# A change to a kernel

A Trainium2 kernel in Tile. Each change is traced through the code before it is run; then its result is given, and at the end why.

## The kernel

This version passes the check below. Parts that the changes do not touch are left out, as marked.

~~~python
from contextlib import ExitStack
import concourse.bass as bass
import concourse.tile as tile
from concourse import mybir
from concourse.bass import ts
from concourse.masks import make_identity
from concourse._compat import with_exitstack
F32 = mybir.dt.float32
F32R = mybir.dt.float32r
BF16 = mybir.dt.bfloat16
I32 = mybir.dt.int32
AF = mybir.ActivationFunctionType
ALU = mybir.AluOpType
AX = mybir.AxisListType
PSUM = bass.MemoryType.PSUM
P = 128
EPS = 1e-5
NEG = -1e30
HD = 8
HB = 32
SHIFT = 96
EB = 256
@with_exitstack
def attn_moe_kernel(
    ctx: ExitStack,
    tc: tile.TileContext,
    x: bass.AP,
    wq: bass.AP,
    wk: bass.AP,
    wv: bass.AP,
    wo: bass.AP,
    b_out: bass.AP,
    wr: bass.AP,
    shared: bass.AP,
    routed: bass.AP,
    rope: bass.AP,
    out: bass.AP,
):
    nc = tc.nc
    B, T, D = x.shape
    KC = D // P
    TT = T // P
    NT = B * TT
    NH = D // HD
    NSEL = routed.shape[0] // P
    WR = routed.shape[1]
    I = WR // 3 // KC
    IC = I // P
    WS = shared.shape[1]
    IS = WS // 3 // KC
    ISC = IS // P
    G = 4
    NKV = NH // G
    NK = NKV * HD
    NC = NKV // G
    J = 3
    NS = -(-NKV // J)
    KR = SHIFT + 2 * J
    QSCALE = HD**-0.5
    FT = 4
    NTOK = NT * P
    ET = EB // P
    RW = 4
    NBLK = (2 * NTOK - NSEL) // EB + NSEL
    NFULL = 2 * NTOK // EB
    NLIKELY = NBLK - 2
    const = ctx.enter_context(tc.tile_pool(name="const", bufs=1))
    keep = ctx.enter_context(tc.tile_pool(name="keep", bufs=1))
    dram = ctx.enter_context(
        tc.tile_pool(name="dram", bufs=1, space=bass.MemoryType.DRAM)
    )
    small = ctx.enter_context(tc.tile_pool(name="small", bufs=4))
    shared_pool = ctx.enter_context(tc.tile_pool(name="shared", bufs=1))
    ps_mm = ctx.enter_context(tc.tile_pool(name="ps_mm", bufs=5, space=PSUM))
    ps_tp = ctx.enter_context(tc.tile_pool(name="ps_tp", bufs=2, space=PSUM))
    ps_av = ctx.enter_context(tc.tile_pool(name="ps_av", bufs=1, space=PSUM))
    early = ExitStack()
    aconst = early.enter_context(tc.tile_pool(name="aconst", bufs=1))
    work = early.enter_context(tc.tile_pool(name="work", bufs=2))
    xs = keep.tile([P, NT, D], F32, name="xs")
    records = keep.tile([P, NT, 2, RW], I32, name="records")
    rows = dram.tile([NTOK, D], F32, name="rows")
    NSLOT = NSEL * NTOK + (NBLK - NSEL) * EB
    NREG = -(-NSLOT // (16 * EB)) * 16
    slots = dram.tile([NREG * EB, RW], I32, name="slots")
    sums = dram.tile([NTOK + EB, D], F32, name="sums")
    ident = const.tile([P, P], F32, name="ident")
    make_identity(nc, ident)
    def load_x(b):
        nc.sync.dma_start(
            out=xs[:, ts(b, TT), :], in_=x[b].rearrange("(t p) d -> p t d", p=P)
        )
    load_x(0)
    wqkv = aconst.tile([P, KC, D + 2 * NK], F32, name="wqkv")
    for w, lo, n in ((wq, 0, D), (wk, D, NK), (wv, D + NK, NK)):
        nc.scalar.dma_start(
            out=wqkv[:, :, lo : lo + n], in_=w.rearrange("(k p) n -> p k n", p=P)
        )
    ropes = aconst.tile([P, 2, TT, HD], F32, name="ropes")
# ... lines 100 to 102 left out
    wo_sb = aconst.tile([P, KC, D], F32, name="wo_sb")
    nc.scalar.dma_start(out=wo_sb, in_=wo.rearrange("(k p) n -> p k n", p=P))
    bias = aconst.tile([P, D], F32, name="bias")
    nc.scalar.dma_start(out=bias, in_=b_out.partition_broadcast(P))
    wr_sb = const.tile([P, KC, NSEL], F32, name="wr_sb")
    nc.scalar.dma_start(out=wr_sb, in_=wr)
    mask = aconst.tile([P, P], BF16, name="mask")
    nc.gpsimd.memset(mask, 0.0)
    nc.gpsimd.affine_select(
        out=mask,
        in_=mask,
        pattern=[[-1, P]],
        compare_op=ALU.is_ge,
        fill=NEG,
        base=0,
        channel_multiplier=1,
    )
    ident_b = aconst.tile([P, P], BF16, name="ident_b")
    nc.vector.tensor_copy(ident_b, ident)
    ident_r = aconst.tile([P, P], F32R, name="ident_r")
    nc.vector.tensor_copy(ident_r, ident)
    place1 = aconst.tile([P, J, 1], F32, name="place1")
    nc.gpsimd.memset(place1[SHIFT:P], 1.0)
    for sign, base in ((1, 0), (-1, 1)):
        nc.gpsimd.affine_select(
            out=place1[SHIFT:P],
            in_=place1[SHIFT:P],
            pattern=[[-2 * sign, J], [0, 1]],
            compare_op=ALU.is_ge,
            fill=0.0,
            base=base,
            channel_multiplier=sign,
        )
    qAs, ksts, v_aug = {}, {}, {}
    def clear_operands(i):
        qAs[i] = aconst.tile([P, NS * G, T], F32R, name=f"qA_{i}")
        engine = nc.gpsimd if i > 0 else nc.vector
        engine.memset(qAs[i][:, (NS - 1) * G :, :].bitcast(F32), 0.0)
        t = ksts[i] = aconst.tile([P, NKV, T], F32R, name=f"kst_{i}")
        engine.memset(t[0:SHIFT].bitcast(F32), 0.0)
    def set_ones(i):
        t = ksts[i]
        for k0 in range(0, NKV, J):
            n = min(J, NKV - k0)
            nc.scalar.copy(
                t[SHIFT:P, k0 : k0 + n, :], place1[SHIFT:P, 0:n, :].to_broadcast([P - SHIFT, n, T])
            )
    def clear_values(i):
        for tt in range(TT):
            t = v_aug[i * TT + tt] = aconst.tile([P, NKV, 32], F32, name=f"v_aug{i}_{tt}")
            nc.gpsimd.memset(t, 0.0)
            nc.gpsimd.memset(t[:, :, HD : HD + 1], 1.0)
    half = const.tile([P, FT], F32, name="half")
    nc.gpsimd.memset(half, -0.5)
    ws_sb = const.tile([P, WS], F32, name="ws_sb")
    def set_up_router():
        nonlocal order, ones, before, upto, region0, fills, blocks, cum, unused
        order = const.tile([P, NSEL], F32, name="order")
        for e in range(NSEL):
            nc.gpsimd.memset(order[:, e : e + 1], float(NSEL - e))
        ones = const.tile([P, P], BF16, name="ones")
        before = const.tile([P, P], BF16, name="before")
        nc.gpsimd.memset(ones, 1.0)
        nc.gpsimd.affine_select(
            out=before,
            in_=ones,
            pattern=[[1, P]],
            compare_op=ALU.is_gt,
            fill=0.0,
            base=0,
            channel_multiplier=-1,
        )
        upto = const.tile([P, 2 * NSEL, 2 * NSEL], F32, name="upto")
        nc.gpsimd.memset(upto, 1.0)
        nc.gpsimd.affine_select(
            out=upto,
            in_=upto,
            pattern=[[1, 2 * NSEL], [-1, 2 * NSEL]],
            compare_op=ALU.is_ge,
            fill=0.0,
            base=0,
            channel_multiplier=0,
        )
        def counter(name, *pattern, base=0):
            sizes = [n for _, n in pattern]
            i = const.tile([P, *sizes], I32, name=f"{name}_i")
            nc.gpsimd.iota(i, pattern=[*map(list, pattern)], base=base, channel_multiplier=0)
            f = const.tile([P, *sizes], F32, name=name)
            nc.vector.tensor_copy(f, i)
            return f
        region0 = counter("region0", (NTOK, NSEL))
        fills = counter("fills", (-P, 2), (EB, NTOK // EB - 1), base=EB + P)
        blocks = counter("blocks", (1, NBLK - NSEL))
        cum = const.tile([P, NT + 1, NSEL], BF16, name="cum")
        nc.vector.memset(cum[:, 0, :], 0.0)
        unused = aconst.tile([NREG, EB, RW], I32, name="unused")
        nc.gpsimd.memset(unused, 0)
        nc.gpsimd.iota(
            unused[:, :, 1], pattern=[[1, EB]], base=NTOK, channel_multiplier=0
        )
        nc.gpsimd.memset(records, 0)
        nc.gpsimd.iota(
            records[:, :, :, 0], pattern=[[P, NT], [0, 2]], base=0, channel_multiplier=1
        )
        nc.gpsimd.iota(
            records[:, :, :, 1], pattern=[[1, NT], [0, 2]], base=0, channel_multiplier=NT
        )
    order = ones = before = upto = region0 = fills = blocks = cum = unused = None
    def moments(mv, i, src):
        st = small.tile([P, 6], F32, tag="st", name="st")
        nc.vector.bn_stats(st, src)
        nc.vector.bn_aggr(mv[:, i, :], st)
    def rstd(mv, n):
        r = small.tile([P, n], F32, tag=f"rstd{n}", name="r")
        nc.gpsimd.tensor_scalar(r, mv[:, :, 1], EPS, None, ALU.add)
        nc.gpsimd.tensor_tensor(r, r, half[:, 0:n], ALU.pow)
        return r
    def normed(dst, src, mv, r, i):
        nc.vector.tensor_scalar(
            dst, src, mv[:, i, 0:1], r[:, i : i + 1], ALU.subtract, ALU.mult
        )
    timeline = []
    def at(when, step, *args):
        timeline.append((when, len(timeline), step, args))
    held = {}
    def clear_slots():
        nc.scalar.dma_start(out=slots.rearrange("(p r) c -> p r c", r=EB), in_=unused)
    PIECES = 8
    def load_shared(i):
        some = ts(i, WS // PIECES)
        nc.scalar.dma_start(out=ws_sb[:, some], in_=shared[:, some])
    def norm1(b):
        mv = small.tile([P, TT, 2], F32, tag="mv1", name=f"mv1_{b}", bufs=2)
        for tt in range(TT):
            moments(mv, tt, xs[:, b * TT + tt, :])
        held["mv1", b] = mv, rstd(mv, TT)
    def normed1(b):
        mv, r = held.pop(("mv1", b))
        for tt in range(TT):
            xn = work.tile([P, D], F32, tag="xn", name=f"xn{b}_{tt}")
            normed(xn, xs[:, b * TT + tt, :], mv, r, tt)
            held["xn", b, tt] = xn
    def transposed(b, tt):
        xn = held.pop(("xn", b, tt))
        pt = ps_tp.tile([P, KC, P], F32, tag="tp", name=f"pxn{b}_{tt}")
        for k in range(KC):
            nc.tensor.transpose(pt[:, k, :], xn[:, ts(k, P)], ident)
        xnT = work.tile([P, KC, P], F32, tag="xnT", name=f"xnT{b}_{tt}")
        nc.scalar.copy(xnT, pt)
        held["xnT", b, tt] = xnT
    def copier(b):
        return nc.scalar.copy if b < 2 else nc.vector.tensor_copy
    NHK = (D + NK) // HD
    H2 = HD // 2
    def project(b, tt):
        xnT = held.pop(("xnT", b, tt))
        pq = ps_tp.tile([P, D + 2 * NK], F32, tag="tp", name=f"pq{b}_{tt}")
        for k in range(KC):
            nc.tensor.matmul(
                pq,
                lhsT=xnT[:, k, :],
# ... lines 264 to 266 left out
            )
        nc.scalar.copy(
            v_aug[b % 3 * TT + tt][:, :, 0:HD],
            pq[:, D + NK :].rearrange("p (h d) -> p h d", d=HD),
        )
        heads = pq[:, 0 : D + NK].rearrange("p (h d) -> p h d", d=HD)
        ra = work.tile([P, NHK, HD], F32, tag="ra", name=f"ra{b}_{tt}", bufs=1)
        rb = work.tile([P, NHK, HD], F32, tag="rb", name=f"rb{b}_{tt}", bufs=1)
        cos, sin = ropes[:, 0, tt, :], ropes[:, 1, tt, :]
        nc.vector.tensor_tensor(
            ra, heads, cos.unsqueeze(1).to_broadcast([P, NHK, HD]), ALU.mult
        )
        for to, of in ((0, H2), (H2, 0)):
            nc.vector.tensor_tensor(
                rb[:, :, to : to + H2],
                heads[:, :, of : of + H2],
                sin[:, to : to + H2].unsqueeze(1).to_broadcast([P, NHK, H2]),
                ALU.mult,
            )
        full = work.tile([P, NHK, HD], F32, tag="full", name=f"full{b}_{tt}")
        engine = nc.vector if b == 0 and tt > 0 else nc.gpsimd
        engine.tensor_tensor(full, ra, rb, ALU.add)
        qs = work.tile([P, NS * G, J * HB], F32R, tag="qs", name=f"qs{b}_{tt}")
        ks = work.tile([P, NKV * HB], F32R, tag="ks", name=f"ks{b}_{tt}")
        held["qs", b, tt] = full, qs, ks
    def split(b, tt, i):
        full, qs, ks = held["qs", b, tt]
        if i == 0:
            to = ks.rearrange("p (h b a d) -> p h b a d", b=2, a=2, d=HD)
            of = full[:, NH:, :].unsqueeze(2).to_broadcast([P, NKV, 2, HD])
            pairs = [(to[:, :, :, 0, :], to[:, :, :, 1, :], of)]
        else:
            c, b2 = divmod(i - 1, 2)
            n = heads_in(c)
            to = qs[:, ts(c, G), 0 : n * HB].rearrange(
                "p g (j a b d) -> p j g a b d", a=2, b=2, d=HD
            )
            of = full[:, c * J * G : (c * J + n) * G, :].rearrange(
                "p (j g) d -> p j g d", g=G
            )
            pairs = [(to[:, :, :, 0, b2, :], to[:, :, :, 1, b2, :], of)]
        engine = nc.vector if b == 0 and tt > 0 else nc.gpsimd
        for low, high, of in pairs:
            engine.tensor_copy(high, of)
            engine.tensor_tensor(low, of, high, ALU.subtract)
    def heads_in(c):
        return min(J, NKV - c * J)
    def keysT(b, tt):
        ks = held["qs", b, tt][2]
        if tt == 0:
            held["kA", b] = work.tile(
                [SHIFT, NS, T], F32R, tag="kA", name=f"kA{b}", bufs=1
            )
        kA = held["kA", b]
        pt = ps_tp.tile([P, NS, P], F32, tag="tp", name=f"pkT{b}_{tt}")
        for c in range(NS):
            n = heads_in(c) * HB
            nc.tensor.matmul(
                pt[0:n, c, :],
                lhsT=ks[:, c * SHIFT : c * SHIFT + n],
                rhs=ident_r,
                start=True,
                stop=True,
            )
        whole = NKV // J
        copied = copier(b - 1)
        copied(kA[:, 0:whole, ts(tt, P)], pt[0:SHIFT, 0:whole, :])
        if whole < NS:
            copied(kA[0:n, whole, ts(tt, P)], pt[0:n, whole, :])
    def keys_apart(b):
        kA, kst = held.pop(("kA", b)), ksts[b % 3]
        for j in range(J):
            n = len(range(j, NKV, J))
            part = slice(HB * j, HB * j + HB)
            nc.sync.dma_start(
                out=kst[part, j:NKV:J, :].bitcast(F32), in_=kA[part, 0:n, :].bitcast(F32)
            )
    def queriesT(b, tt, c):
        qs = held["qs", b, tt][1]
        n = heads_in(c) * HB
        pt = ps_tp.tile([P, G, P], F32, tag="tp", name=f"pqT{b}_{tt}_{c}")
        for g in range(G):
            nc.tensor.matmul(
                pt[0:n, g, :],
                lhsT=qs[:, c * G + g, 0:n],
                rhs=ident_r,
                start=True,
                stop=True,
            )
        nc.scalar.copy(qAs[b % 3][0:n, ts(c, G), ts(tt, P)], pt[0:n])
    def maxima_of(b, tt):
        width = (tt + 1) * P
        for c in range(NS):
            per = min(512 // width, heads_in(c))
            for k0 in range(0, heads_in(c), per):
                nk = min(per, heads_in(c) - k0)
                ng = 512 // (nk * width)
                for g0 in range(0, G, ng):
                    yield c, c * J + k0, nk, g0, ng
    def maxima(b, tt, c, k0, nk, g0, ng):
        qA, kst = qAs[b % 3], ksts[b % 3]
        if ("nmx", b, tt) not in held:
            held["nmx", b, tt] = small.tile(
                [P, NKV, G], F32, tag="nmx", name=f"nmx{b}_{tt}", bufs=2
            )
        nmx = held["nmx", b, tt]
        width = (tt + 1) * P
        sc = ps_mm.tile([P, ng, nk, width], F32, tag="mm", name="sc")
        for g in range(ng):
            nc.tensor.matmul(
                sc[:, g, :, :],
                lhsT=qA[0:SHIFT, c * G + g0 + g, ts(tt, P)],
                rhs=kst[0:SHIFT, k0 : k0 + nk, 0:width],
                start=True,
                stop=False,
            )
            nc.tensor.matmul(
                sc[:, g, :, width - P :],
                lhsT=ident_b,
                rhs=mask.unsqueeze(1).to_broadcast([P, nk, P]),
                start=False,
                stop=True,
            )
        nc.vector.tensor_reduce(
            nmx[:, k0 : k0 + nk, g0 : g0 + ng].rearrange("p k g -> p g k"),
            sc,
            AX.X,
            ALU.max,
            negate=True,
        )
    def split_shift(b, tt):
        nmx = held.pop(("nmx", b, tt))
        nhl = small.tile([P, NKV, 2, G], F32R, tag="nhl", name=f"nhl{b}_{tt}", bufs=2)
        nc.vector.tensor_copy(nhl[:, :, 1, :], nmx)
        nc.vector.tensor_tensor(nhl[:, :, 0, :], nmx, nhl[:, :, 1, :], ALU.subtract)
        held["nhl", b, tt] = nhl
    def shiftT(b, tt):
        nhl = held.pop(("nhl", b, tt))
        pm = ps_tp.tile([2 * NH, P], F32, tag="tp", name=f"pm{b}_{tt}")
        nc.tensor.matmul(
            pm,
            lhsT=nhl.rearrange("p k a g -> p (k a g)"),
            rhs=ident_r,
            start=True,
            stop=True,
        )
        nm = work.tile([2 * NH, P], F32R, tag="nm", name=f"nm{b}_{tt}")
        nc.vector.tensor_copy(nm, pm)
        for c in range(NS):
            n = 2 * heads_in(c)
            lo = c * J * 2 * G
            nc.sync.dma_start(
                out=qAs[b % 3][SHIFT : SHIFT + n, ts(c, G), ts(tt, P)].bitcast(F32),
                in_=nm[lo : lo + n * G, :].bitcast(F32),
            )
    def weights_of(b, kv, s, t):
        sc = ps_mm.tile([P, G, P], F32, tag="mm", name="scT")
        nc.tensor.matmul(
            sc,
            lhsT=ksts[b % 3][0:KR, kv, ts(s, P)],
            rhs=qAs[b % 3][0:KR, ts(kv // J, G), ts(t, P)],
            start=True,
            stop=True,
        )
        e = work.tile([P, G, P], F32, tag="ex", name="ex", bufs=EX)
        nc.scalar.activation(e, sc, AF.Exp, scale=QSCALE)
        if s == t:
            nc.gpsimd.affine_select(
                out=e,
                in_=e,
                pattern=[[0, G], [1, P]],
                compare_op=ALU.is_ge,
                fill=0.0,
                base=0,
                channel_multiplier=-1,
            )
        held["ex", b, kv, s, t] = e
    def values(b, c, s, t):
        if s == 0:
            held["av", b, c, t] = ps_av.tile([P, 512], F32, tag="av", name=f"av{b}_{c}_{t}")
        av = held["av", b, c, t]
        for j in range(G):
            e = held.pop(("ex", b, c * G + j, s, t))
            nc.tensor.matmul(
                av[32 * j : 32 * j + 32, :],
                lhsT=v_aug[b % 3 * TT + s][:, c * G + j, :],
                rhs=e.rearrange("p g t -> p (g t)"),
                start=(s == 0),
                stop=(s == t),
            )
        if s == t:
            avs = work.tile([P, 512], F32, tag="avs", name="avs")
            copier(b)(avs, held.pop(("av", b, c, t)))
            held["avs", b, c, t] = avs
    def softmaxed(b, c, t):
        avs = held.pop(("avs", b, c, t))
        if c == 0:
            held["cx", b, t] = work.tile([P, D], F32, tag="cx", name=f"cx{b}_{t}", bufs=4)
        cx = held["cx", b, t]
        pt = ps_tp.tile([P, G, G, 32], F32, tag="tp", name="pav")
        for g in range(G):
            nc.tensor.transpose(
                pt[:, g, :, :].rearrange("p j r -> p (j r)"), avs[:, ts(g, P)], ident
            )
        rs = small.tile([P, G, G], F32, tag="rs", name="rs")
        nc.vector.reciprocal(
            rs, pt[:, :, :, HD : HD + 1].rearrange("p g j x -> p g (j x)")
        )
        nc.vector.tensor_tensor(
            cx[:, ts(c, P)].rearrange("p (j g d) -> p g j d", j=G, g=G),
            pt[:, :, :, 0:HD],
            rs.unsqueeze(3).to_broadcast([P, G, G, HD]),
            ALU.mult,
        )
    def contextT(b, t):
        cx = held.pop(("cx", b, t))
        pt = ps_tp.tile([P, KC, P], F32, tag="tp", name=f"pcx{b}_{t}")
        for k in range(KC):
            nc.tensor.transpose(pt[:, k, :], cx[:, ts(k, P)], ident)
        cxT = work.tile([P, KC, P], F32, tag="cxT", name=f"cxT{b}_{t}")
        nc.scalar.copy(cxT, pt)
        held["cxT", b, t] = cxT
    def projected(b, t):
        cxT = held.pop(("cxT", b, t))
        py = ps_tp.tile([P, D], F32, tag="tp", name=f"py{b}_{t}")
        for k in range(KC):
            nc.tensor.matmul(
                py,
                lhsT=cxT[:, k, :],
# ... lines 496 to 499 left out
        if t == 0:
            held["y", b] = (
                work.tile([P, TT, D], F32, tag="y", name=f"y{b}", bufs=1),
                small.tile([P, TT, 2], F32, tag="mvy", name=f"mvy{b}", bufs=2),
# ... lines 504 to 507 left out
    def norm_y(g):
        held["mvy", g] = rstd(held["y", g][1], TT)
    def normed_y(g):
        (y, mvy), r = held["y", g], held.pop(("mvy", g))
        for i in range(TT):
            normed(y[:, i, :], y[:, i, :], mvy, r, i)
    def residual(g, i):
        y, n = held["y", g][0], g * TT + i
        nc.gpsimd.tensor_tensor(xs[:, n, :], xs[:, n, :], y[:, i, :], ALU.add)
    def norm2(g):
        del held["y", g]
        mv2 = small.tile([P, TT, 2], F32, tag="mv2", name=f"mv2_{g}", bufs=2)
        for i in range(TT):
            moments(mv2, i, xs[:, g * TT + i, :])
        held["mv2", g] = mv2, rstd(mv2, TT)
    def normed2(g):
        mv2, r = held.pop(("mv2", g))
        xn = shared_pool.tile([P, TT, D], F32, tag="x2n", name=f"x2n{g}")
        for i in range(TT):
            normed(xn[:, i, :], xs[:, g * TT + i, :], mv2, r, i)
        held["x2n", g] = xn
        nc.sync.dma_start(
            out=rows[g * T : (g + 1) * T, :].rearrange("(t p) d -> p t d", p=P), in_=xn
        )
    def tokensT(g, i):
        if i == 0:
            held["x2T", g] = shared_pool.tile(
                [P, KC, T], F32, tag="x2T", name=f"x2T{g}", bufs=3
            )
        pt = ps_tp.tile([P, KC, P], F32, tag="tp", name=f"px2{g}_{i}")
        for k in range(KC):
            nc.tensor.transpose(pt[:, k, :], held["x2n", g][:, i, ts(k, P)], ident)
        nc.scalar.copy(held["x2T", g][:, :, ts(i, P)], pt)
    def sel(name, n=NSEL):
        return small.tile([P, TT, n] if n else [P, TT], F32, tag=name, name=name, bufs=2)
    def wide(a):
        return a.unsqueeze(2).to_broadcast([P, TT, NSEL])
    def logits(g):
        pl = ps_tp.tile([P, TT, NSEL], F32, tag="tp", name=f"pl{g}")
# ... lines 547 to 556 left out
        nc.scalar.activation(s, pl, AF.Exp, scale=-1.0)
        held["s", g] = s
    def best(s, k):
        m, eq, pr, hot = sel(f"m{k}", 0), sel("eq"), sel("pr", 0), sel(f"hot{k}")
        nc.vector.tensor_reduce(m, s, AX.X, ALU.max)
        nc.vector.tensor_tensor(eq, s, wide(m), ALU.is_equal)
        nc.vector.tensor_tensor(
            eq, eq, order.unsqueeze(1).to_broadcast([P, TT, NSEL]), ALU.mult
        )
        nc.vector.tensor_reduce(pr, eq, AX.X, ALU.max)
        nc.vector.tensor_tensor(hot, eq, wide(pr), ALU.is_equal)
        return m, hot
    def first_choice(g):
        s = held["s", g]
        nc.vector.tensor_scalar_add(s, s, 1.0)
        nc.vector.reciprocal(s, s)
        m1, hot1 = best(s, 1)
        nc.vector.scalar_tensor_tensor(s, hot1, -2.0, s, ALU.mult, ALU.add)
        held["best", g] = m1, hot1
    def second_choice(g):
        m1, hot1 = held.pop(("best", g))
        m2, hot2 = best(held.pop(("s", g)), 2)
        chosen = small.tile([P, TT, NSEL], BF16, tag="chosen", name="chosen", bufs=2)
        nc.vector.tensor_tensor(chosen, hot1, hot2, ALU.add)
        for i in range(TT):
            n = g * TT + i
            nc.vector.tensor_tensor(
                cum[:, n + 1, :], cum[:, n, :], chosen[:, i, :], ALU.add
            )
        held["hot", g] = hot1, hot2, chosen
        held["best", g] = m1, m2
    def shares(g):
        m1, m2 = held.pop(("best", g))
        den = sel("den", 0)
        nc.vector.tensor_tensor(den, m1, m2, ALU.add)
        nc.vector.reciprocal(den, den)
        held["weight", g] = m1, m2, den
    def places(g):
        hot1, hot2, chosen = held.pop(("hot", g))
        place = ps_tp.tile([P, TT, NSEL], F32, tag="tp", name=f"place{g}")
# ... lines 597 to 608 left out
        for k, hot in enumerate((hot1, hot2)):
            to_row = sel("to_row")
            nc.vector.tensor_tensor(to_row, hot, row, ALU.mult)
            to = small.tile([P, TT], I32, tag=f"to{k}", name=f"to{k}", bufs=2)
# ... lines 613 to 637 left out
    def parts(w, ic):
        n = ic * P * KC
        gate, up = (
            w[:, lo : lo + n].rearrange("p (k i) -> p k i", k=KC) for lo in (0, n)
        )
        return gate, up, w[:, 2 * n :].rearrange("p (i d) -> p i d", d=D)
    def gate_up(w, ic, i, xT):
        gate, up, _ = parts(w, ic)
        gu = ps_mm.tile([P, 2, xT.shape[2]], F32, tag="mm", name="gu")
# ... lines 647 to 656 left out
    def down(w, ic, act, t):
        po = ps_mm.tile([P, D], F32, tag="mm", name="po")
        d = parts(w, ic)[2]
        for k in range(ic):
            nc.tensor.matmul(
                po,
                lhsT=act[:, k, ts(t, P)],
                rhs=d[:, k, :],
                start=(k == 0),
                stop=(k == ic - 1),
            )
        return po
    def shared_gate_up(b, i):
        if i == 0:
            held["act", b] = shared_pool.tile([P, ISC, T], F32, tag="sact", name=f"sact{b}")
        x2T = held["x2T", b]
        gu = gate_up(ws_sb, ISC, i, x2T)
        if b == B - 1:
            sg = shared_pool.tile([P, T], F32, tag="th", name="sg", bufs=2)
# ... lines 676 to 678 left out
        th = shared_pool.tile([P, T], F32, tag="th", name="th", bufs=2)
# ... lines 680 to 684 left out
    def shared_down(b, t):
        po = down(ws_sb, ISC, held["act", b], t)
        n = b * TT + t
        if b == B - 1:
            nc.vector.tensor_tensor(acc[:, n, :], po, acc[:, n, :], ALU.add)
            return
        ya = shared_pool.tile([P, D], F32, tag="ya", name=f"ya{b}_{t}", bufs=2)
        nc.vector.tensor_copy(ya, po)
        nc.sync.dma_start(out=of_tiles(n, 1), in_=ya.unsqueeze(1))
    def of_tiles(n, count):
        return sums[0:NTOK, :].rearrange("(p n) d -> p n d", n=NT)[:, n : n + count, :]
    def clear_sums():
        zero = shared_pool.tile([P, D], F32, tag="ya", name="zero", bufs=2)
        nc.gpsimd.memset(zero, 0.0)
        zeros = zero.unsqueeze(1).to_broadcast([P, TT, D])
        nc.scalar.dma_start(out=of_tiles((B - 1) * TT, TT), in_=zeros)
        rest = sums[NTOK : NTOK + EB, :].rearrange("(p n) d -> p n d", p=P)
        nc.scalar.dma_start(out=rest, in_=zeros[:, 0:ET, :])
    def block_table():
        pc = ps_tp.tile([P, NSEL], F32, tag="tp", name="pc")
        nc.tensor.matmul(pc, lhsT=ones, rhs=cum[:, NT, :], start=True, stop=True)
        FB = NTOK // EB - 1
        shape = [P, 2, NSEL, FB]
        more = tables.tile(shape, F32, name="more")
# ... lines 709 to 715 left out
        nb = const.tile([P, kinds], F32, name="nb")
# ... lines 717 to 722 left out
        run = tables.tile([P, kinds, kinds], F32, name="run")
        nc.vector.tensor_tensor(run, upto, nbs, ALU.mult)
        end = const.tile([P, kinds], F32, name="end")
        nc.vector.tensor_reduce(end, run, AX.X, ALU.add)
        lag = const.tile([P, kinds], F32, name="lag")
        nc.vector.tensor_copy(lag, nb)
        for lo, op in ((NSEL - 1, ALU.subtract), (NSEL, ALU.add)):
            some = lag[:, lo : kinds - 1]
            nc.vector.tensor_tensor(some, some, nb[:, 0 : kinds - 1 - lo], op)
        final = const.tile([P, 1], F32, name="final")
        nc.vector.tensor_scalar_add(final, end[:, kinds - 1 :], -1.0)
        block = const.tile([P, NBLK - NSEL], F32, name="block")
        nc.vector.tensor_scalar(block, blocks, final, None, ALU.min)
        shape = [P, NBLK - NSEL, kinds]
        def by_expert(a):
            return a.unsqueeze(1).to_broadcast(shape)
        def by_block(a):
            return a.unsqueeze(2).to_broadcast(shape)
        def summed(name, a):
            t = const.tile([P, NBLK - NSEL], F32, name=name)
            nc.vector.tensor_reduce(t, a, AX.X, ALU.add)
            return t
        past = tables.tile(shape, F32, name="past")
        nc.vector.tensor_tensor(past, by_expert(end), by_block(block), ALU.is_le)
        expert = summed("expert", past)
        over = const.tile([P, NBLK - NSEL], F32, name="over")
# ... lines 749 to 752 left out
        which = const.tile([P, NBLK - NSEL], I32, name="which")
# ... lines 754 to 758 left out
        first = const.tile([P, NBLK - NSEL], I32, name="first")
# ... lines 760 to 762 left out
        empty = const.tile([P, NBLK - NSEL], F32, name="empty")
# ... lines 764 to 770 left out
        used = const.tile([P, 3], I32, name="used")
# ... lines 772 to 774 left out
        seldom = const.tile([P, 2], F32, name="seldom")
# ... lines 776 to 781 left out
    def gathered(dst, src, idx):
        nc.gpsimd.indirect_dma_start(
            out=dst,
            out_offset=None,
            in_=src,
            in_offset=bass.IndirectOffsetOnAxis(ap=idx, axis=0),
        )
    def number(engine, a, b, most):
        return engine.value_load(a[0:1, b : b + 1], min_val=0, max_val=most)
    def fetch_weights(b):
        w = held["w", b] = wpool.tile([P, WR], F32, tag="w", name=f"w{b}")
        if b < NSEL:
            nc.sync.dma_start(out=w, in_=routed[ts(b, P), :])
            return
        e = number(nc.sync, which, b - NSEL, NSEL - 1)
        nc.sync.dma_start(
            out=w.unsqueeze(1),
            in_=routed.rearrange("(e p) w -> p e w", p=P)[:, bass.ds(e, 1), :],
        )
    def fetch_records(b):
        held["of", b] = ffn.tile([P, ET, RW], I32, tag="of", name=f"of{b}", bufs=12)
        if b < NSEL:
            of = slots[b * NTOK : b * NTOK + EB, :]
        else:
            s = number(nc.sync, first, b - NSEL, NSLOT - EB)
            of = slots[bass.ds(s, EB), :]
        order = "(p t) c -> p t c" if b < NFULL else "(t p) c -> p t c"
        nc.sync.dma_start(out=held["of", b], in_=of.rearrange(order, t=ET))
    def fetch_rows(b, tiles):
        for t in tiles:
            xg = ffn.tile([P, D], F32, tag="xg", name=f"xg{b}_{t}", bufs=6 * ET)
            held.setdefault(("xg", b), []).append(xg)
            gathered(xg, rows, held["of", b][:, t, 0:1])
    def turned(xg, b):
        n = len(xg) * P
        pt = ps_tp.tile([P, KC, n], F32, tag="tp", name=f"pxg{b}")
        for t, rows_of in enumerate(xg):
            for k in range(KC):
                nc.tensor.transpose(pt[:, k, ts(t, P)], rows_of[:, ts(k, P)], ident)
        xgT = ffn.tile([P, KC, n], F32, tag=f"xgT{n}", name=f"xgT{b}")
        nc.scalar.copy(xgT, pt)
        return xgT
    def block_gate_up(w, xgT, b):
        n = xgT.shape[2]
        act = ffn.tile([P, IC, n], F32, tag=f"act{n}", name=f"act{b}")
        for i in range(IC):
            gu = gate_up(w, IC, i, xgT)
            sg = ffn.tile([P, n], F32, tag=f"sg{n}", name="sg", bufs=3)
            nc.scalar.activation(sg, gu[:, 0, :], AF.Silu)
            nc.vector.tensor_tensor(act[:, i, :], sg, gu[:, 1, :], ALU.mult)
        return act
    def block_down(w, b, act, of, tiles):
        for i, t in enumerate(tiles):
            po = down(w, IC, act, i)
            y = ffn.tile([P, D], F32, tag="yb", name=f"yb{b}_{t}", bufs=4)
            nc.vector.tensor_scalar(y, po, of[:, t, 2:3].bitcast(F32), None, ALU.mult)
            put = nc.gpsimd.indirect_dma_start(
                out=sums,
                out_offset=bass.IndirectOffsetOnAxis(ap=of[:, t, 1:2], axis=0),
                in_=y,
                in_offset=None,
                compute_op=ALU.add,
            )
            tc.declare_no_dep(put.ins, group=f"sums{b}", reason="rows differ")
            tc.add_to_no_dep_group(f"sums{b}", put.ins)
    def fetch_sums(g):
        nc.sync.dma_start(out=acc[:, ts(g, FT), :], in_=of_tiles(g * FT, FT))
    def span(g, tiles):
        return slice(g * FT + tiles[0], g * FT + tiles[-1] + 1)
    def third_norm(g, tiles):
        n = len(tiles)
        mv3 = small.tile([P, n, 2], F32, tag="mv3", name=f"mv3_{g}", bufs=2)
        for i, j in enumerate(tiles):
            moments(mv3, i, acc[:, g * FT + j, :])
        r = rstd(mv3, n)
        held["norm", g, tiles[0]] = mv3, r
    def scaled(g, tiles):
        mv3, r = held.pop(("norm", g, tiles[0]))
        n = len(tiles)
        mr = small.tile([P, n], F32, tag="mr", name="mr", bufs=2)
        nc.vector.scalar_tensor_tensor(mr, mv3[:, :, 0], -1.0, r, ALU.mult, ALU.mult)
        for i, j in enumerate(tiles):
            a = acc[:, g * FT + j, :]
            nc.scalar.activation(
                a, a, AF.Identity, scale=r[:, i : i + 1], bias=mr[:, i : i + 1]
            )
    def with_residual(g, tiles):
        n = span(g, tiles)
        nc.vector.tensor_tensor(acc[:, n, :], acc[:, n, :], xs[:, n, :], ALU.add)
        nc.sync.dma_start(
            out=out.rearrange("b (t p) d -> p (b t) d", p=P)[:, n, :], in_=acc[:, n, :]
        )
    EX = 9
# ... lines 875 to 878 left out
    for i, a in enumerate((-2.2, -0.93, 0.03)):
        at(a, clear_operands, i)
        at((-1.7, a, a)[i], set_ones, i)
# ... lines 882 to 885 left out
    for tt in range(TT):
        at(-2, transposed, 0, tt)
        at(-1.9, project, 0, tt)
        at(-1.85, split, 0, tt, 0)
        at(-1.84, keysT, 0, tt)
        for c in range(NS):
            at(-1.84 + 0.02 * c, split, 0, tt, 2 * c + 1)
            at(-1.84 + 0.02 * c, split, 0, tt, 2 * c + 2)
            at(-1.83 + 0.02 * c, queriesT, 0, tt, c)
    at(-1.835, keys_apart, 0)
    for b in range(B):
        if b > 0:
            at(b - 2.08, norm1, b)
            at(b - 2.035, normed1, b)
            for tt in range(TT):
# ... lines 901 to 903 left out
                for i in range(1 + 2 * NS):
                    at(a + 0.09 + 0.03 * i, split, b, tt, i)
                at(a + 0.22, keysT, b, tt)
                for c in range(NS):
                    at(a + 0.28 + 0.06 * c, queriesT, b, tt, c)
            at(b - 1.25, keys_apart, b)
        when = b - 0.98
        for tt in range(TT):
            for m in maxima_of(b, tt):
                at(when, maxima, b, tt, *m)
                when += 0.032
            at(when + 0.001, split_shift, b, tt)
            at(when + 0.07, shiftT, b, tt)
        last = b == B - 1
        parts_of = [(c, t) for c in range(NC) for t in range(TT)]
        when, unit = b, 0.98 / (NC * 3 * G)
        if b == 0:
            parts_of.sort(key=lambda part: part[1])
            when, unit = -0.4, 0.04
        for c, t in parts_of:
            if b == 0 and t > 0:
                when = max(when, 0)
            for s in range(t + 1):
                for j in range(G):
                    at(when, weights_of, b, c * G + j, s, t)
                    when += unit
                at(when + 0.05, values, b, c, s, t)
            a = when + (0.1 if last else 0.12)
            at(a, softmaxed, b, c, t)
            if c == NC - 1:
                at(a + 0.05, contextT, b, t)
                at(a + 0.09, projected, b, t)
        a = b + (1.175 if last else 1.24)
        at(a if last else a - 0.04, norm_y, b)
        at(a, normed_y, b)
        for t in range(TT):
            at(a + 0.02 + 0.01 * t, residual, b, t)
        at(a + 0.07, norm2, b)
        at(a + (0.07 if last else 0.125), normed2, b)
        if last:
            for t in range(TT):
# ... lines 945 to 971 left out
    for i in range(ISC):
        a = 0.04 + 0.036 * i if i < ISC - 3 else 0.36 if i < ISC - 1 else 0.43
        at(B + a, shared_gate_up, B - 2, i)
    for t in range(TT):
        at(B + 0.43, shared_down, B - 2, t)
    def free_early():
        nonlocal acc, wpool, ffn, tables
        early.close()
        tables = ctx.enter_context(
            tc.tile_pool(name="tables", bufs=1, reuse_waits="tile")
        )
        late = ctx.enter_context(tc.tile_pool(name="late", bufs=1))
        acc = late.tile([P, NT, D], F32, name="acc")
        wpool = ctx.enter_context(tc.tile_pool(name="wpool", bufs=3, reuse_waits="tile"))
        ffn = ctx.enter_context(tc.tile_pool(name="ffn", bufs=2))
    def make_table():
        nonlocal which, first, used
        which, first, used = block_table()
    acc = wpool = ffn = tables = which = first = used = None
    AHEAD = 2
# ... lines 992 to 999 left out
    PRE = 6
# ... lines 1001 to 1003 left out
        for _, _, step, args in sorted(timeline, key=lambda e: e[:2]):
# ... lines 1005 to 1033 left out
        w, of, now = held.pop(("w", b)), held.pop(("of", b)), xgT
# ... lines 1035 to 1050 left out
    NF = NT // FT
    full, most, rest = (range(n, z) for n, z in ((0, FT), (0, FT - TT), (FT - TT, FT)))
# ... lines 1053 to 1081 left out
def _rope_constants(np, T, dim, theta=10000.0):
    f = np.float32
    inv = (f(1.0) / np.power(f(theta), np.arange(0, dim, 2, dtype=f) / f(dim))).astype(f)
    freqs = np.outer(np.arange(T, dtype=f), inv).astype(f)
    cos, sin = np.cos(freqs), np.sin(freqs)
    both = np.stack([np.concatenate([cos, cos], 1), np.concatenate([-sin, sin], 1)])
    return np.ascontiguousarray(
        both.reshape(2, T // 128, 128, dim).transpose(2, 0, 1, 3).astype(f)
    )
def kernel(**inputs):
# ... lines 1092 to 1094 left out
    def given(name):
        return np.asarray(inputs["L0_" + name])
    def rows_inner(w):
        u, o, i = w.shape
        return np.ascontiguousarray(w.reshape(u, o, i // 128, 128).transpose(0, 3, 2, 1))
    x = given("attn_x")
    D = x.shape[2]
# ... lines 1102 to 1105 left out
    def laid_out(w):
        return rows_inner(w).transpose(1, 0, 2, 3).reshape(128, w.shape[0], -1)
    sg, su, sd = (given("ffn_" + name) for name in ("sg", "su", "sd"))
    one = [w.reshape(1, -1, D) for w in (sg, su)] + [sd.transpose(1, 0, 2).reshape(1, D, -1)]
# ... lines 1110 to 1115 left out
    for name, a in arrays.items():
        a = np.ascontiguousarray(a)
        fed[f"in_{name}"] = a
        args.append(
            nc.dram_tensor(
# ... lines 1121 to 1123 left out
    args.append(nc.dram_tensor("out_0", x.shape, F32, kind="ExternalOutput").ap())
# ... lines 1125 to 1128 left out
~~~

## The check

Each version is built for the chip and then run in the instruction-level simulator with its race detector on. The run must end, and the outputs must be finite and agree with the reference within bounds. A version can fail by a data race, a semaphore race, a deadlock, NaN or inf, wrong values, a read of memory that it has not written, or a refusal by the build. The simulator fills memory that was never written with NaN and refuses most reads of bytes that still belong to an earlier tile. Tile gives a tile its slot at its first write; tiles of one tag take their slots in the order in which the code first writes them, while other ready work may be reordered; a deadlock over slots is found when the kernel is built.

## Change 1, to the kernel above

~~~diff
--- before.py
+++ after.py
@@ -18,7 +18,9 @@
 NEG = -1e30
 HD = 8
 HB = 32
-SHIFT = 96
+RB = 64
+KS = HB + 2
+KR = KS + 2
 EB = 256
 @with_exitstack
 def attn_moe_kernel(
@@ -53,9 +55,8 @@
     NKV = NH // G
     NK = NKV * HD
     NC = NKV // G
-    J = 3
-    NS = -(-NKV // J)
-    KR = SHIFT + 2 * J
+    J = P // RB
+    NS = NKV // J
     QSCALE = HD**-0.5
     FT = 4
     NTOK = NT * P
@@ -121,32 +122,19 @@
     nc.vector.tensor_copy(ident_b, ident)
     ident_r = aconst.tile([P, P], F32R, name="ident_r")
     nc.vector.tensor_copy(ident_r, ident)
-    place1 = aconst.tile([P, J, 1], F32, name="place1")
-    nc.gpsimd.memset(place1[SHIFT:P], 1.0)
-    for sign, base in ((1, 0), (-1, 1)):
-        nc.gpsimd.affine_select(
-            out=place1[SHIFT:P],
-            in_=place1[SHIFT:P],
-            pattern=[[-2 * sign, J], [0, 1]],
-            compare_op=ALU.is_ge,
-            fill=0.0,
-            base=base,
-            channel_multiplier=sign,
-        )
-    qAs, ksts, v_aug = {}, {}, {}
+    NQ = NH * HB
+    qs_of = [aconst.tile([P, NQ + RB - HB], F32R, name=f"qs_{i}") for i in range(TT)]
+    ks_of = [aconst.tile([P, NS, J, RB], F32R, name=f"ks_{i}") for i in range(TT)]
+    qAs, ksts = (
+        [aconst.tile([P, n, T], F32R, name=f"{name}_{i}") for i in range(3)]
+        for name, n in (("qA", NS * G), ("kst", NS))
+    )
+    v_aug = {}
     def clear_operands(i):
-        qAs[i] = aconst.tile([P, NS * G, T], F32R, name=f"qA_{i}")
-        engine = nc.gpsimd if i > 0 else nc.vector
-        engine.memset(qAs[i][:, (NS - 1) * G :, :].bitcast(F32), 0.0)
-        t = ksts[i] = aconst.tile([P, NKV, T], F32R, name=f"kst_{i}")
-        engine.memset(t[0:SHIFT].bitcast(F32), 0.0)
-    def set_ones(i):
-        t = ksts[i]
-        for k0 in range(0, NKV, J):
-            n = min(J, NKV - k0)
-            nc.scalar.copy(
-                t[SHIFT:P, k0 : k0 + n, :], place1[SHIFT:P, 0:n, :].to_broadcast([P - SHIFT, n, T])
-            )
+        ks, qs = ks_of[i].bitcast(F32), qs_of[i].bitcast(F32)
+        nc.gpsimd.memset(ks[:, :, :, HB:], 0.0)
+        nc.gpsimd.memset(ks[:, :, :, KS:KR], 1.0)
+        nc.vector.memset(qs[:, NQ:], 0.0)
     def clear_values(i):
         for tt in range(TT):
             t = v_aug[i * TT + tt] = aconst.tile([P, NKV, 32], F32, name=f"v_aug{i}_{tt}")
@@ -286,117 +274,89 @@
         full = work.tile([P, NHK, HD], F32, tag="full", name=f"full{b}_{tt}")
         engine = nc.vector if b == 0 and tt > 0 else nc.gpsimd
         engine.tensor_tensor(full, ra, rb, ALU.add)
-        qs = work.tile([P, NS * G, J * HB], F32R, tag="qs", name=f"qs{b}_{tt}")
-        ks = work.tile([P, NKV * HB], F32R, tag="ks", name=f"ks{b}_{tt}")
-        held["qs", b, tt] = full, qs, ks
+        held["qs", b, tt] = full
     def split(b, tt, i):
-        full, qs, ks = held["qs", b, tt]
+        full = held["qs", b, tt]
         if i == 0:
-            to = ks.rearrange("p (h b a d) -> p h b a d", b=2, a=2, d=HD)
+            to = ks_of[tt][:, :, :, 0:HB].rearrange(
+                "p c j (b a d) -> p (c j) b a d", b=2, a=2, d=HD
+            )
             of = full[:, NH:, :].unsqueeze(2).to_broadcast([P, NKV, 2, HD])
             pairs = [(to[:, :, :, 0, :], to[:, :, :, 1, :], of)]
         else:
             c, b2 = divmod(i - 1, 2)
-            n = heads_in(c)
-            to = qs[:, ts(c, G), 0 : n * HB].rearrange(
-                "p g (j a b d) -> p j g a b d", a=2, b=2, d=HD
-            )
-            of = full[:, c * J * G : (c * J + n) * G, :].rearrange(
-                "p (j g) d -> p j g d", g=G
-            )
+            to = qs_of[tt][:, ts(c, NQ // NS)].rearrange(
+                "p (g j a b d) -> p j g a b d", j=J, a=2, b=2, d=HD
+            )
+            of = full[:, ts(c, J * G), :].rearrange("p (j g) d -> p j g d", g=G)
             pairs = [(to[:, :, :, 0, b2, :], to[:, :, :, 1, b2, :], of)]
         engine = nc.vector if b == 0 and tt > 0 else nc.gpsimd
         for low, high, of in pairs:
             engine.tensor_copy(high, of)
             engine.tensor_tensor(low, of, high, ALU.subtract)
-    def heads_in(c):
-        return min(J, NKV - c * J)
     def keysT(b, tt):
-        ks = held["qs", b, tt][2]
-        if tt == 0:
-            held["kA", b] = work.tile(
-                [SHIFT, NS, T], F32R, tag="kA", name=f"kA{b}", bufs=1
-            )
-        kA = held["kA", b]
+        ks = ks_of[tt]
         pt = ps_tp.tile([P, NS, P], F32, tag="tp", name=f"pkT{b}_{tt}")
         for c in range(NS):
-            n = heads_in(c) * HB
             nc.tensor.matmul(
-                pt[0:n, c, :],
-                lhsT=ks[:, c * SHIFT : c * SHIFT + n],
+                pt[:, c, :],
+                lhsT=ks[:, c].rearrange("p j r -> p (j r)"),
                 rhs=ident_r,
                 start=True,
                 stop=True,
             )
-        whole = NKV // J
-        copied = copier(b - 1)
-        copied(kA[:, 0:whole, ts(tt, P)], pt[0:SHIFT, 0:whole, :])
-        if whole < NS:
-            copied(kA[0:n, whole, ts(tt, P)], pt[0:n, whole, :])
-    def keys_apart(b):
-        kA, kst = held.pop(("kA", b)), ksts[b % 3]
-        for j in range(J):
-            n = len(range(j, NKV, J))
-            part = slice(HB * j, HB * j + HB)
-            nc.sync.dma_start(
-                out=kst[part, j:NKV:J, :].bitcast(F32), in_=kA[part, 0:n, :].bitcast(F32)
-            )
+        copier(b - 1)(ksts[b % 3][:, :, ts(tt, P)], pt)
     def queriesT(b, tt, c):
-        qs = held["qs", b, tt][1]
-        n = heads_in(c) * HB
+        qs = qs_of[tt]
         pt = ps_tp.tile([P, G, P], F32, tag="tp", name=f"pqT{b}_{tt}_{c}")
         for g in range(G):
+            own = qs[:, (c * G + g) * J * HB :]
             nc.tensor.matmul(
-                pt[0:n, g, :],
-                lhsT=qs[:, c * G + g, 0:n],
+                pt[:, g, :],
+                lhsT=bass.AP(own.tensor, own.offset, (own.ap[0], (HB, J), (1, RB))),
                 rhs=ident_r,
                 start=True,
                 stop=True,
             )
-        nc.scalar.copy(qAs[b % 3][0:n, ts(c, G), ts(tt, P)], pt[0:n])
-    def maxima_of(b, tt):
-        width = (tt + 1) * P
-        for c in range(NS):
-            per = min(512 // width, heads_in(c))
-            for k0 in range(0, heads_in(c), per):
-                nk = min(per, heads_in(c) - k0)
-                ng = 512 // (nk * width)
-                for g0 in range(0, G, ng):
-                    yield c, c * J + k0, nk, g0, ng
-    def maxima(b, tt, c, k0, nk, g0, ng):
+        nc.scalar.copy(qAs[b % 3][:, ts(c, G), ts(tt, P)], pt)
+    def half_of(j, rows):
+        return slice(j * RB, j * RB + rows)
+    def maxima_of(tt):
+        ng = 512 // ((tt + 1) * P)
+        return [(c, g0, ng) for c in range(NS) for g0 in range(0, G, ng)]
+    def maxima(b, tt, c, g0, ng):
         qA, kst = qAs[b % 3], ksts[b % 3]
         if ("nmx", b, tt) not in held:
             held["nmx", b, tt] = small.tile(
-                [P, NKV, G], F32, tag="nmx", name=f"nmx{b}_{tt}", bufs=2
+                [P, J, NS, G], F32, tag="nmx", name=f"nmx{b}_{tt}", bufs=2
             )
         nmx = held["nmx", b, tt]
         width = (tt + 1) * P
-        sc = ps_mm.tile([P, ng, nk, width], F32, tag="mm", name="sc")
+        sc = [ps_mm.tile([P, ng, width], F32, tag="mm", name="sc") for j in range(J)]
         for g in range(ng):
+            for j in range(J):
+                nc.tensor.matmul(
+                    sc[j][:, g, :],
+                    lhsT=qA[half_of(j, KS), c * G + g0 + g, ts(tt, P)],
+                    rhs=kst[half_of(j, KS), c, 0:width],
+                    start=(g == 0),
+                    stop=False,
+                )
+        for j in range(J):
             nc.tensor.matmul(
-                sc[:, g, :, :],
-                lhsT=qA[0:SHIFT, c * G + g0 + g, ts(tt, P)],
-                rhs=kst[0:SHIFT, k0 : k0 + nk, 0:width],
-                start=True,
-                stop=False,
-            )
-            nc.tensor.matmul(
-                sc[:, g, :, width - P :],
+                sc[j][:, :, width - P :],
                 lhsT=ident_b,
-                rhs=mask.unsqueeze(1).to_broadcast([P, nk, P]),
+                rhs=mask.unsqueeze(1).to_broadcast([P, ng, P]),
                 start=False,
                 stop=True,
             )
-        nc.vector.tensor_reduce(
-            nmx[:, k0 : k0 + nk, g0 : g0 + ng].rearrange("p k g -> p g k"),
-            sc,
-            AX.X,
-            ALU.max,
-            negate=True,
-        )
+            nc.vector.tensor_reduce(
+                nmx[:, j, c, g0 : g0 + ng], sc[j], AX.X, ALU.max, negate=True
+            )
     def split_shift(b, tt):
         nmx = held.pop(("nmx", b, tt))
-        nhl = small.tile([P, NKV, 2, G], F32R, tag="nhl", name=f"nhl{b}_{tt}", bufs=2)
+        nhl = small.tile([P, J, 2, NS * G], F32R, tag="nhl", name=f"nhl{b}_{tt}", bufs=2)
+        nmx = nmx.rearrange("p j c g -> p j (c g)")
         nc.vector.tensor_copy(nhl[:, :, 1, :], nmx)
         nc.vector.tensor_tensor(nhl[:, :, 0, :], nmx, nhl[:, :, 1, :], ALU.subtract)
         held["nhl", b, tt] = nhl
@@ -405,42 +365,42 @@
         pm = ps_tp.tile([2 * NH, P], F32, tag="tp", name=f"pm{b}_{tt}")
         nc.tensor.matmul(
             pm,
-            lhsT=nhl.rearrange("p k a g -> p (k a g)"),
+            lhsT=nhl.rearrange("p j a n -> p (j a n)"),
             rhs=ident_r,
             start=True,
             stop=True,
         )
         nm = work.tile([2 * NH, P], F32R, tag="nm", name=f"nm{b}_{tt}")
         nc.vector.tensor_copy(nm, pm)
-        for c in range(NS):
-            n = 2 * heads_in(c)
-            lo = c * J * 2 * G
+        for j in range(J):
             nc.sync.dma_start(
-                out=qAs[b % 3][SHIFT : SHIFT + n, ts(c, G), ts(tt, P)].bitcast(F32),
-                in_=nm[lo : lo + n * G, :].bitcast(F32),
-            )
-    def weights_of(b, kv, s, t):
-        sc = ps_mm.tile([P, G, P], F32, tag="mm", name="scT")
-        nc.tensor.matmul(
-            sc,
-            lhsT=ksts[b % 3][0:KR, kv, ts(s, P)],
-            rhs=qAs[b % 3][0:KR, ts(kv // J, G), ts(t, P)],
-            start=True,
-            stop=True,
-        )
-        e = work.tile([P, G, P], F32, tag="ex", name="ex", bufs=EX)
-        nc.scalar.activation(e, sc, AF.Exp, scale=QSCALE)
-        if s == t:
-            nc.gpsimd.affine_select(
-                out=e,
-                in_=e,
-                pattern=[[0, G], [1, P]],
-                compare_op=ALU.is_ge,
-                fill=0.0,
-                base=0,
-                channel_multiplier=-1,
-            )
-        held["ex", b, kv, s, t] = e
+                out=qAs[b % 3][j * RB + KS : j * RB + KR, :, ts(tt, P)].bitcast(F32),
+                in_=nm[ts(j, 2 * NS * G), :].bitcast(F32),
+            )
+    def weights_of(b, c, s, t):
+        sc = [ps_mm.tile([P, G, P], F32, tag="mm", name="scT") for j in range(J)]
+        for j in range(J):
+            nc.tensor.matmul(
+                sc[j],
+                lhsT=ksts[b % 3][half_of(j, KR), c, ts(s, P)],
+                rhs=qAs[b % 3][half_of(j, KR), ts(c, G), ts(t, P)],
+                start=True,
+                stop=True,
+            )
+        for j in range(J):
+            e = work.tile([P, G, P], F32, tag="ex", name="ex", bufs=EX)
+            nc.scalar.activation(e, sc[j], AF.Exp, scale=QSCALE)
+            if s == t:
+                nc.gpsimd.affine_select(
+                    out=e,
+                    in_=e,
+                    pattern=[[0, G], [1, P]],
+                    compare_op=ALU.is_ge,
+                    fill=0.0,
+                    base=0,
+                    channel_multiplier=-1,
+                )
+            held["ex", b, c * J + j, s, t] = e
     def values(b, c, s, t):
         if s == 0:
             held["av", b, c, t] = ps_av.tile([P, 512], F32, tag="av", name=f"av{b}_{c}_{t}")
@@ -876,9 +836,9 @@
     at(0.7, clear_sums)
     for i in range(PIECES):
         at(-0.3 + 0.19 * i, load_shared, i)
-    for i, a in enumerate((-2.2, -0.93, 0.03)):
-        at(a, clear_operands, i)
-        at((-1.7, a, a)[i], set_ones, i)
+    for i in range(TT):
+        at(-2.2, clear_operands, i)
+    for i in range(3):
         at((-1.97, -0.96, 0.02)[i], clear_values, i)
     at(0.5, set_up_router)
     at(-2.3, norm1, 0)
@@ -892,7 +852,6 @@
             at(-1.84 + 0.02 * c, split, 0, tt, 2 * c + 1)
             at(-1.84 + 0.02 * c, split, 0, tt, 2 * c + 2)
             at(-1.83 + 0.02 * c, queriesT, 0, tt, c)
-    at(-1.835, keys_apart, 0)
     for b in range(B):
         if b > 0:
             at(b - 2.08, norm1, b)
@@ -902,16 +861,15 @@
                 at(a, transposed, b, tt)
                 at(a + 0.05, project, b, tt)
                 for i in range(1 + 2 * NS):
-                    at(a + 0.09 + 0.03 * i, split, b, tt, i)
+                    at(a + 0.09 + 0.024 * i, split, b, tt, i)
                 at(a + 0.22, keysT, b, tt)
                 for c in range(NS):
-                    at(a + 0.28 + 0.06 * c, queriesT, b, tt, c)
-            at(b - 1.25, keys_apart, b)
+                    at(a + 0.28 + 0.045 * c, queriesT, b, tt, c)
         when = b - 0.98
         for tt in range(TT):
-            for m in maxima_of(b, tt):
+            for m in maxima_of(tt):
                 at(when, maxima, b, tt, *m)
-                when += 0.032
+                when += 0.07
             at(when + 0.001, split_shift, b, tt)
             at(when + 0.07, shiftT, b, tt)
         last = b == B - 1
@@ -924,9 +882,9 @@
             if b == 0 and t > 0:
                 when = max(when, 0)
             for s in range(t + 1):
-                for j in range(G):
-                    at(when, weights_of, b, c * G + j, s, t)
-                    when += unit
+                for j in range(0, G, J):
+                    at(when, weights_of, b, (c * G + j) // J, s, t)
+                    when += J * unit
                 at(when + 0.05, values, b, c, s, t)
             a = when + (0.1 if last else 0.12)
             at(a, softmaxed, b, c, t)
~~~

### Trace

1. The diff, hunk by hunk.
- Constants: SHIFT goes; RB=64, KS=34, KR=36.
- J=P//RB=2, NS=NKV//J.
- place1 and set_ones go. New aconst tiles are qs_of, ks_of, qAs and ksts. clear_operands clears the pads.
- project: tags qs and ks go. split writes ks_of[tt] and qs_of[tt].
- keysT copies straight into ksts. kA and keys_apart go.
- queriesT uses a hand-built lhsT of two overlapping windows.
- maxima takes two "mm" tiles, uses start=(g==0), and lays out nmx anew; split_shift lays out nhl anew.
- shiftT issues two DMAs into partitions 34:36 and 98:100.
- weights_of handles two heads per call, with two "mm" and two "ex" tiles.
- Timeline: new times; clear_operands runs at -2.2.

2. Sizes. The input shapes are not printed, so they are derived. `cx[:, ts(c, P)]` holds G·G·HD=128 columns per c. `pq` of D+2·NK = 1.5·D fp32 must fit 512 columns, and `unit = 0.98/(NC*3*G)` counts three (s,t) pairs. That gives D=256 and TT=2, so NH=32, NKV=8, NC=2, T=256. The new values are J=2, NS=4, NQ=1024, with qs_of at 1056 columns and NQ//NS=256. Parts of project and of the timeline are left out; nothing below rests on them except that no printed line adds another write to qs_of.

3. Space per partition. Old: qA 3×12 KiB, kst 3×8, qs 2×4.5, ks 2×1, kA 3, total 74 KiB. New: qA 3×16, kst 3×4, qs_of 2×4.125, ks_of 2×2, total 72.25 KiB. The total shrinks. In PSUM, pkT and pqT are [P,4,128] fp32, 2 KiB, one bank each. Each sc is 4×128 or 2×256 columns, also one bank.

4. ks_of. Is every byte written before keysT reads it? `memset(ks[:, :, :, HB:], 0.0)` covers columns 32:64 of each half, and `ks[:, :, :, KS:KR]` then becomes 1.0, both at -2.2. split i=0 writes 0:32 at -1.85, and keysT runs at -1.84. `(c j)` merges because c steps 128 = J×64. After the transpose, each half of kst has key rows 0:32, zeros in 32:34, ones in 34:36 and zeros after. The copy fills all 128 partitions. For b>0, split 0 is at a+0.09 and keysT at a+0.22, so the order holds there too.

5. qs_of writes. split i=2c+1 and i=2c+2 write columns 256c to 256c+255 as (g j a b d), with b2=0 and b2=1, so block c is complete after both. The only other write is `nc.vector.memset(qs[:, NQ:], 0.0)`, columns 1024:1056. Columns 0:1024 have no clearing write.

6. qs_of reads. `own = qs[:, (c * G + g) * J * HB :]` starts at 256c+64g. The pattern `(HB, J), (1, RB)` reads [own, own+64) and [own+32, own+96).
- c=0, g=0: columns 0:96.
- c=0, g=3: own=192; the second window is 224:288, which reaches 32 columns into block 1.
- c=1, g=3: reaches 512:544. c=2, g=3: reaches 768:800.
- c=3, g=3: own=960; the second window is 992:1056, and the memset of step 5 covers its tail.
The later dims step elements along the partition, which is what the Trainium skill, "SBUF — State Buffer", allows for an operand; the pattern stays inside the row. So queriesT(c) needs the first 32 columns of block c+1 to have been written.

7. Is block c+1 written in time for b=0? The steps run in the order of `sorted(timeline, key=lambda e: e[:2])`. The splits are at `-1.84 + 0.02 * c` and queriesT at `-1.83 + 0.02 * c`.
- c=0: splits -1.84, queriesT -1.83.
- c=1: splits -1.82, queriesT -1.81.
- c=2: splits -1.80, queriesT -1.79.
- c=3: splits -1.78, queriesT -1.77.
queriesT(0,tt,0) at -1.83 is written before the splits of block 1 at -1.82. b=0 is the first use of qs_of[tt]. The g=3 matmul therefore reads qs_of[0][:, 256:288] with no earlier writer. Tile sees a read followed by a write and orders the later split behind the read, so the gap exists on every schedule. It repeats for c=1 and c=2 and for tt=1. The old code read only `qs[:, c * G + g, 0:n]`, inside its own block, which is why these times were enough before.

8. Where do those bytes go if the read is let through? They hold the NaN fill. Stationary columns 96:128 become partitions 96:128 of `pt[:, 3, :]`, and each output sums over all 128 tokens, so whole rows are NaN. `nc.scalar.copy` moves them into qA columns 3, 7 and 11. maxima reads `half_of(1, KS)`, rows 64:98, which includes 96 and 97. The key rows there are zero, but NaN×0 is NaN. shiftT overwrites only rows 98:100. weights_of reads rows 64:100 and gets NaN scores for g=3, j=1, which pass through Exp and values into batch 0's output. The fault is not harmless on either path.

9. b>0. The splits for block 1 are at a+0.162 and a+0.186, before queriesT 0 at a+0.28. Block 3 is at a+0.258 and a+0.282, before queriesT 2 at a+0.37. Each overlap reads finite data, which the zero key rows cancel or the shifts replace.

10. maxima in PSUM. For tt=0, ng=4: g=0 starts the bank and g=1..3 run without start. The Trainium skill, "PSUM — Partial Sum Buffer", states that a first matmul clears the bits of the whole bank on the quadrants it writes, and that later matmuls overwrite where the bit is clear. The outputs span 128 partitions and the columns are disjoint, so each g overwrites. The mask matmul then adds on columns width−128 onward, where the bits are set. The two row halves (0:34 and 64:98) write separate tiles sc[0] and sc[1], so they use separate banks. The full-array mask matmul follows the half-array ones into the same bank; the Trainium skill does not say how two tiling modes interact in one bank, so this stays a small open risk.

11. Shift rows. nhl is (j a c g), so nm row = 32j+16a+(4c+g). The DMA for j takes 32 rows into 2 partitions × 16 columns × 128 elements, which matches in count and order. A DMA, not an engine, writes at partition 34. The ones in key rows 34:36 add the low and high parts. Head cJ+j in weights_of matches the `(j g)` slice of `full` in split.

12. Slots. Each call takes 2 of the 5 "mm" slots, and each is released by a reduce or Exp within the same call. For "ex", the pairs are 0.082 apart and values runs 0.05 after its group ends, so only one further pair is written first. That makes 6 live tiles against EX=9. No cycle forms. The waits removed with keys_apart guarded only kA and its DMAs; kst is now ordered by the direct copy.

13. Weighing. Space, slots, banks and index maps close, and no printed operand breaks a stated hardware rule, so the build is expected to succeed. One fault is certain on every schedule: the g=3 matmul of queriesT(0,0,0) reads qs_of[0][:, 256:288] before any instruction has written it. The NaN of step 8 follows from that read and comes after it; it is the close second if the simulator lets the read pass. The bank question of step 10 is only possible and comes later. The forecast is a failure at the read of never-written memory.

Verdict before the run: it reads memory that it has not written, or goes out of bounds (chance of passing: 4 in 100).

### Result

The version was refused by the build.

~~~text
AssertionError: matmul: the stationary operand (lhsT) lowers to [[1056, 128], [32, 2], [1, 64]], which must be a [K, M] pattern with exactly one free dimension (got 3 dims including the partition dim); slice or rearrange lhsT so its free dims merge (the compiler back end: "RHS AP can only have one free dimension")
  line 1084, in kernel: attn_moe_kernel(tc, *args)
  line 963, in attn_moe_kernel: step(*args)
  line 314, in queriesT: nc.tensor.matmul(
~~~

## Trying a fix

The build refuses the `lhsT` of `queriesT`: `[1056, 128]` is the partition dim of `qs_of`, while `[32, 2], [1, 64]` are the two overlapping windows `(HB, J), (1, RB)`. Steps of 32 between runs of 64 cannot merge, and a stationary operand may have one free dimension. Step 6 allowed this pattern wrongly. A repair can supply 128 plain columns with the two heads at 0 and 64. Interleaving chunks `c` and `c + 1` in 32-column pieces does so inside the same 1056 columns; full padding would double the tile. Two 64-column matmuls would instead put an F32R output at partition 64. Windows still reach neighbouring pieces that batch 0 has not yet written, as step 7 found for the old layout, so `clear_operands` must clear all of `qs`.

~~~diff
--- before.py
+++ after.py
@@ -135,5 +135,5 @@
         nc.gpsimd.memset(ks[:, :, :, HB:], 0.0)
         nc.gpsimd.memset(ks[:, :, :, KS:KR], 1.0)
-        nc.vector.memset(qs[:, NQ:], 0.0)
+        nc.vector.memset(qs[:, 0:], 0.0)
     def clear_values(i):
         for tt in range(TT):
@@ -286,7 +286,7 @@
         else:
             c, b2 = divmod(i - 1, 2)
-            to = qs_of[tt][:, ts(c, NQ // NS)].rearrange(
-                "p (g j a b d) -> p j g a b d", j=J, a=2, b=2, d=HD
-            )
+            to = qs_of[tt][:, ts(c // 2, 2 * NQ // NS)].rearrange(
+                "p (g j f a b d) -> p f j g a b d", j=J, f=2, a=2, b=2, d=HD
+            )[:, c % 2]
             of = full[:, ts(c, J * G), :].rearrange("p (j g) d -> p j g d", g=G)
             pairs = [(to[:, :, :, 0, b2, :], to[:, :, :, 1, b2, :], of)]
@@ -311,8 +311,8 @@
         pt = ps_tp.tile([P, G, P], F32, tag="tp", name=f"pqT{b}_{tt}_{c}")
         for g in range(G):
-            own = qs[:, (c * G + g) * J * HB :]
+            lo = ((c // 2 * G + g) * J * 2 + c % 2) * HB
             nc.tensor.matmul(
                 pt[:, g, :],
-                lhsT=bass.AP(own.tensor, own.offset, (own.ap[0], (HB, J), (1, RB))),
+                lhsT=qs[:, lo : lo + P],
                 rhs=ident_r,
                 start=True,
~~~

Each window is now one run of 128 columns. The last starts at 928 and ends at 1056, so it stays inside the tile. `split` keeps three free dims, with steps 128 for `g` and 64 for `j`. The wider memset precedes every split, so foreign rows are finite and meet zero key rows or are replaced by the shifts. Space is unchanged. The remaining risk is a later fault that the refusal hid, such as half-array F32R matmuls or PSUM groups in `maxima`. Chance of passing: 77 in 100.

The patched version passed the check.

The passing check confirms that one run of 128 columns with heads at 0 and 64 keeps the values; it was not run on a chip. The patch cures the fault and keeps the change. No run tested the wider memset alone. The "F32R output" named in the try is inexact: `pt` is an `F32` tile, and only the operands of those matmuls are F32R. "Must clear all of `qs`" is too strong: for batch 0, moving the splits of `c + 1` before `queriesT` of `c` would also serve. In batch 0 those splits now wait both for the memset and for the earlier window reads.

## Why change 1 failed

The deciding rule comes from the message: a stationary operand must be a [K, M] pattern with exactly one free dimension. With an inner step of 1, two free dims of more than one element merge only where the outer step equals the inner run. The assertion fires while `step(*args)` traces the timeline, before any read takes place.

Before the change, `qs[:, c * G + g, 0:n]` was one run. The new `ks[:, c].rearrange("p j r -> p (j r)")` is safe too, because `j` steps RB.

On a chip. The build refuses this version, so no program exists and nothing reaches a chip.

The trace in hindsight. Step 6 visited the faulty operand and cleared it: "The later dims step elements along the partition, which is what the Trainium skill ... allows for an operand; the pattern stays inside the row." That rule says where partitions come from; it does not settle how many free dims a stationary operand may have. Step 13 built on it: "no printed operand breaks a stated hardware rule, so the build is expected to succeed". That expectation is false, and the read that step 13 called certain on every schedule never ran.

The printed code gave a warning: every other printed `lhsT` is a plain slice, a whole tile or a rearrange merged to one run. Step 4 made the merge test for `ks_of`; the same test was not made for the windows of `qs_of`.

The counts in steps 2, 3 and 7 hold. The unwritten read of columns 256:288 follows from the times but was not run. The patched version keeps the times, so its batch 0 windows still reach pieces not yet split; the wider memset makes them zeros instead of unwritten bytes.

To carry over. When a change gives a matmul a new lhsT, above all a hand-built `bass.AP`, check that its free dims merge into one (outer step equal to the inner run) before tracing what it reads; overlapping windows cannot merge, and a refusal by the build comes before any fault at run time.
